# A change to a kernel

A Trainium2 kernel in raw Bass. Each change is traced through the code before it is run; then its result is given, and at the end why.

## The kernel

This version passes the check below. Parts that the changes do not touch are left out, as marked.

~~~python
import concourse.bass as bass
from concourse import mybir
from contextlib import ExitStack
P = 128
EPS = 1e-05
def macaron_kernel(nc, x, context, Wq, Wk, Wv, Wout, bout, gate_w, gate_b, expert_bias, w1, b1, w2, b2, out):
    fp32, f32r, i32, bf16, fp16 = (mybir.dt.float32, mybir.dt.float32r, mybir.dt.int32, mybir.dt.bfloat16,
                                   mybir.dt.float16)
    ALU = mybir.AluOpType
    ACT = mybir.ActivationFunctionType
    AX = mybir.AxisListType
    ds = bass.ds
    N = x.shape[0] * x.shape[1]
    D = x.shape[2]
    T = N // P
    KEYS = context.shape[0] * context.shape[1]
    KC = KEYS // P
    C = context.shape[2]
    H = Wq.shape[1] // D
    SCALE = float(D) ** -0.5
    SHARPEN = 1.5
    E, F = w1.shape[0], w1.shape[2]
    FC = F // P
    SLOTS = T + E - 1
    G = 4
    NG = T // G
    CH = 8
    NCH = T // CH
    HALF = T // 2
# ... lines 30 to 36 stand in the diff
    xs_rows = xs.rearrange("(p t) w -> p t w", t=T)
    x1 = nc.dram_tensor("x1_packed", [N + P, ROW], fp32, kind="Internal").ap()
    REGION = T + 1
# ... lines 40 to 42 left out
    ctx = ExitStack()
    with ctx:
        def sb(name, shape, dt, where=ctx):
            return where.enter_context(nc.sbuf_tensor(name, shape, dt))
        def sem(name):
            return ctx.enter_context(nc.semaphore(name))
        ROWS = sb("rows", [P, T, ROW], fp32)
        W1H = sb("w1_hi", [P, E, F], f32r)
        W1L = sb("w1_lo", [P, E, F], f32r)
        W2HL = sb("w2_hi_lo", [P, E, FC, 2, D], f32r)
        MH = sb("m_hi", [P, H, KEYS], f32r)
        ML = sb("m_lo", [P, H, KEYS], f32r)
        VWH = sb("vw_hi", [P, H, KC, D], f32r)
        VWL = sb("vw_lo", [P, H, KC, D], f32r)
        XNB = sb("xn_then_xnT_or_oT", [P, 2, G * P], fp32)
        XS = sb("slot_rows", [P, R, ROW], fp32)
        IDN = sb("ident", [P, P], fp32)
        BEFORE = sb("before", [P, P], bf16)
# ... lines 61 to 71 left out
        RS = sb("rstd", [P, G], fp32)
# ... lines 73 to 94 left out
        SU = sb("row_sum", [P, 4], fp32)
# ... lines 96 to 132 stand in the diff
            XTH = sb("slot_xT_hi", [P, 2, P], f32r, ffn)
            XTL = sb("slot_xT_lo", [P, 2, P], f32r, ffn)
            HB = sb("h", [P, 3, F], fp32, ffn)
# ... lines 136 to 139 left out
        with ExitStack() as att:
# ... lines 141 to 143 left out
            PTH = sb("probsT_hi", [P, 2, KC, G * P], f32r, att)
            PTL = sb("probsT_lo", [P, 2, KC, G * P], f32r, att)
        XN = XNB[:, 0, :].rearrange("p (g d) -> p g d", g=G)
# ... lines 147 to 153 stand in the diff
        x_in = [sem(f"x_in{k}") for k in range(NCH)]
        gate_in, small_in, bout_in, ctx_in = sem("gate_w_in"), sem("small_in"), sem("bout_in"), sem("ctx_in")
        attw_in = [sem(f"attw_in{k}") for k in range(2)]
        w_in = [sem(f"w1_then_w2_in{e}") for e in range(E)]
# ... lines 158 to 171 stand in the diff
        pick_step, picked, sums_ready = sem("pick_step"), sem("picked"), sem("sums_ready")
        rank0_ps, rank0_step, low_ready = sem("rank0_ps"), sem("rank0_step"), sem("onehot_low_ready")
        place_step, place_ready, place_ps, islot_ready = (sem("place_step"), sem("place_ready"), sem("place_ps"),
# ... lines 175 to 206 left out
        block = ctx.enter_context(nc.Block())
        HG = H * G
# ... lines 209 to 217 stand in the diff
        EARLY = (EARLY_GROUP + 1) * G - (E - 1)
        LATE = SLOTS - EARLY
        ROW_STEP, STAT_STEP, LOGIT_STEP, RANK_STEP = 1, 2, 4, 6
        EARLY_LINKS = 13
        def router_bank(g, step=0):
# ... lines 223 to 254 left out
        def fill_tails(eng, experts_):
            eng.wait_ge(tail_ready, 1)
            for e in experts_:
                row = register_of(eng, TAIL[0:1, e:e + 1], E * REGION * P - P)
# ... lines 259 to 307 stand in the diff
            sp.wait_ge(fill_ready, 1)
            sp.dma_start(slots[E * REGION * P:, :].rearrange("(j p) w -> p j w", p=P),
                         FILL[:, :].unsqueeze(1).to_broadcast([P, EMPTY, ROW])).then_inc(tail_filled, 16)
            sp.wait_ge(xs_out, 16 * NCH)
            sp.wait_ge(packed_ready, 1)
# ... lines 313 to 359 left out
        def _(pool):
# ... lines 361 to 375 left out
            pool.affine_select(out=BEFORE[:, :], in_=BEFORE[:, :], compare_op=ALU.is_ge, fill=1.0, base=0,
                               pattern=[[-1, P]], channel_multiplier=1)
            pool.iota(PREF[:, :], pattern=[[-1, E]], base=E, channel_multiplier=0,
# ... lines 379 to 385 stand in the diff
                          allow_small_or_imprecise_dtypes=True)
                pool.iota(BASER[:, :], pattern=[[REGION * P, E]], base=0, channel_multiplier=0,
# ... lines 388 to 392 left out
            for c in range(NCH):
                own = slice(CH * c, CH * c + CH)
                pool.wait_ge(x_ve, c + 1)
                apart(pool, pool_passed)
# ... lines 397 to 415 stand in the diff
                if j == 0:
                    pool.wait_ge(islot_ready, 1)
                    pool.wait_ge(xs_out, 16 * NCH)
# ... lines 419 to 431 left out
            def ln_power(job):
                pool.wait_ge(ln_ve, job + 1)
                apart(pool, pool_passed)
# ... lines 435 to 442 stand in the diff
                add_low(0, j)
                if j == CLOSE - 1:
                    ln_power(0)
            def x2_power(g):
                own = slice(G * g, G * g + G)
# ... lines 448 to 492 left out
        def _(act):
# ... lines 494 to 498 left out
            def xT_keep(q):
                act.wait_ge(x_T, q + 1)
                if q >= 2:
                    act.wait_ge(x_logits, q - 1)
                act.activation(XTC[q % 2], BK[XT_BANK[q % 2]][:, :], ACT.Copy).then_inc(xT_kept, 1)
# ... lines 504 to 508 left out
            def ww_evac(h):
                act.wait_ge(ww_ps, h + 1)
# ... lines 511 to 515 left out
            def products(h):
                act.wait_ge(m_ps, h + 1)
                act.activation(MH[:, h, :], BK[M_BANK[h]][:, :], ACT.Copy).then_inc(m_hi, 1)
# ... lines 519 to 541 stand in the diff
                .then_inc(ctxK_ready, 1)
            ww_evac(0)
            wT_evac(1)
            def head(h):
# ... lines 546 to 559 stand in the diff
                    act.wait_ge(ln_T, job)
                for i in tiles_:
                    last = act.activation(XN[:, i, :], ROWS[:, G * job + i, 0:D], ACT.Identity, bias=SH[:, i:i + 1],
                                          scale=RS[:, i:i + 1])
                if i == G - 1:
                    last.then_inc(ln_xn, 1)
            def ln_keep(job, bank):
                act.wait_ge(ln_T, job + 1)
                act.activation(AXH[:, job % 2, :], BK[bank][:, :], ACT.Copy).then_inc(xT_hi, 1)
            def experts(r):
# ... lines 570 to 576 left out
                def step(m):
# ... lines 578 to 584 left out
                    if live(m, 3):
                        j = m - 3
# ... lines 587 to 594 stand in the diff
                        if m >= 2:
                            act.wait_ge(s_h, SLOTS * r + m - 1)
                        act.activation(XTH[:, m % 2, :], BK[m % 2][:, 0:P], ACT.Copy).then_inc(s_xhi, 1)
                    if live(m, -1):
# ... lines 599 to 606 stand in the diff
                    if r == 0 and m == SLOTS + 2:
# ... lines 608 to 656 left out
        def _(dve):
            v = nc.vector
            def x_stats(c):
                dve.wait_ge(x_in[c], 16)
                if c:
                    dve.wait_ge(x_agg, c)
                for i in range(CH):
                    last = v.bn_stats(BN0[:, i, :], ROWS[:, CH * c + i, 0:D])
                last.then_inc(x_bn, 1)
            def x_moments(c):
                dve.wait_ge(x_bn, c + 1)
                for i in range(CH):
                    last = v.bn_aggr(ROWS[:, CH * c + i, SHIFT:SHIFT + 2], BN0[:, i, :])
                last.then_inc(x_agg, 1)
                dve.wait_ge(x_agg, c + 1)
                own = ROWS[:, CH * c:CH * c + CH, RSTD]
                v.tensor_scalar(own, own, EPS, None, ALU.add).then_inc(x_ve, 1)
# ... lines 674 to 676 left out
            def x_shift_of(c):
                dve.wait_ge(x_rstd, c + 1)
                shift_of(slice(CH * c, CH * c + CH)).then_inc(x_shift, 1)
            def gate_weights():
                dve.wait_ge(gate_in, 16)
                v.tensor_reduce(GM[:, 0:1], GWR[:, :], AX.X, ALU.add).then_inc(gw_step, 1)
                dve.wait_ge(gw_step, 1)
                v.tensor_scalar(GM[:, 1:2], GM[:, 0:1], -1.0 / D, None, ALU.mult).then_inc(gw_step, 1)
                dve.wait_ge(gw_step, 2)
                v.tensor_scalar(GWR[:, :], GWR[:, :], GM[:, 1:2], 1.0, ALU.add, ALU.mult).then_inc(gw_step, 1)
            def gate_biases():
# ... lines 688 to 694 stand in the diff
                own = slice(HALF * hf, HALF * hf + HALF)
                wide = lambda b: b[:, :].unsqueeze(1).to_broadcast([P, HALF, E])
                over = lambda b: b.unsqueeze(2).to_broadcast([P, HALF, E])
# ... lines 698 to 700 left out
                dve.wait_ge(x_logits, NCH * (hf + 1))
                dve.wait_ge(x_rstd, 2 * (hf + 1))
                v.tensor_tensor(lg, logits, over(ROWS[:, own, RSTD]), ALU.mult).then_inc(pick_step, 1)
# ... lines 704 to 712 left out
                v.tensor_reduce(MX0[:, :], lg, AX.X, ALU.max).then_inc(pick_step, 1)
                dve.wait_ge(pick_step, done + 6)
                v.tensor_tensor(chosen, lg, over(MX0[:, :]), ALU.is_equal).then_inc(picked, 1)
# ... lines 716 to 719 left out
            def split_ranks(hf):
                own = slice(HALF * hf, HALF * hf + HALF)
# ... lines 722 to 730 stand in the diff
                v.tensor_scalar(RNI[:, 1, :], RNI[:, 0, :], P - 1, None, ALU.bitwise_and).then_inc(rank0_step, 1)
                dve.wait_ge(rank0_step, done + 4)
                v.tensor_copy(LOF[:, own], RNI[:, 1, :]).then_inc(rank0_step, 1)
# ... lines 734 to 744 stand in the diff
                dve.wait_ge(step, count[0])
            tiles_of, ends, starts, spare = (CNT[:, i, :] for i in range(4))
            per_tile = lambda a, n=SLOTS: a.unsqueeze(1).to_broadcast([P, n, E])
            table_count = [[0], [0]]
            def count_tiles(r, total, first, i):
                step, count = table_step[r], table_count[r]
# ... lines 751 to 759 left out
            def experts_of_tiles():
                step, count = table_step[0], table_count[0]
                link(v.tensor_tensor(SEL[:, :, :], per_tile(ends), TIDX[:, :].unsqueeze(2).to_broadcast([P, SLOTS, E]),
                                     ALU.is_le), step, count)
                link(v.tensor_reduce(ETF[:, :], SEL[:, :, :], AX.X, ALU.add), step, count)
                v.tensor_scalar(ET[:, :], ETF[:, :], float(E - 1), None, ALU.min).then_inc(routed, 1)
# ... lines 766 to 768 left out
            def places():
# ... lines 770 to 773 left out
                step, count = table_step[0], table_count[0]
# ... lines 775 to 798 stand in the diff
                link(v.tensor_scalar(spare, tiles_of, float(P), None, ALU.mult), step, count)
                link(v.tensor_tensor(spare, spare, total0, ALU.subtract), step, count)
# ... lines 801 to 805 left out
                v.tensor_scalar(DOFF[:, :], ETF[:, :], float(N), None, ALU.min).then_inc(packed_ready, 1)
            def blocks(first, n, i, after_):
                step, count = table_step[1], table_count[1]
                own = slice(first, first + n)
# ... lines 810 to 842 left out
            def late_table(i):
                step, count = table_step[1], table_count[1]
                if i == 0:
                    dve.wait_ge(total_ps, 3)
                    v.tensor_tensor(TAIL[:, :], total1, BASER[:, :], ALU.add).then_inc(tail_ready, 1)
# ... lines 848 to 853 left out
                elif i == 5:
                    link(v.tensor_scalar(spare, tiles_of, -1.0, float(REGION), ALU.mult, ALU.add), step, count)
                elif i == 6:
# ... lines 857 to 862 stand in the diff
                    .then_inc(m_lo, 1)
                dve.wait_ge(vw_hi, h + 1)
                v.tensor_tensor(VWL[:, h, :, :].rearrange("p c d -> p (c d)"), BK[VW_BANK[h]][:, :],
# ... lines 866 to 879 stand in the diff
                .then_inc(ctx_mean, 1)
            pick_rows(0)
# ... lines 882 to 906 stand in the diff
# ... lines 907 to 927 left out
            def xT_low(job, bank, cols):
                dve.wait_ge(xT_hi, job + 1)
                last = v.tensor_tensor(AXL[:, job % 2, cols], BK[bank][:, cols], AXH[:, job % 2, cols].bitcast(fp32),
                                       ALU.subtract)
                if cols.stop == G * P:
# ... lines 933 to 938 stand in the diff
# ... lines 939 to 952 left out
                    if live(m, 5):
# ... lines 954 to 959 left out
                        if j >= CLOSE:
                            dve.wait_ge(s_yhi, SLOTS * r + j + 1)
                            v.tensor_tensor(row, row, YT[:, j % 2, :], ALU.add).then_inc(s_close, 1)
                    if live(m, 3):
                        j = m - 3
                        dve.wait_ge(s_hhi, SLOTS * r + j + 1)
                        v.scalar_tensor_tensor(out=HTL[:, j % 2, :], in0=BK[4 + j % 2][:, :], scalar=0.0,
                                               in1=HTH[:, j % 2, :].bitcast(fp32), op0=ALU.max,
                                               op1=ALU.subtract).then_inc(s_hlo, 1)
                    if live(m, 0):
# ... lines 970 to 977 stand in the diff
# ... lines 978 to 1129 left out
        def _(pe):
            def x_transposes(q):
                pe.wait_ge(x_in[q // 2], 16)
                if q >= 2:
                    pe.wait_ge(xT_kept, q - 1)
                for i in range(G):
                    last = pe.transpose(BK[XT_BANK[q % 2]][:, i * P:(i + 1) * P], ROWS[:, G * q + i, 0:D], IDN[:, :])
                last.then_inc(x_T, 1)
            def keep_clock():
                pe.matmul(BK[WW_BANK][:, 2 * D:4 * D].rearrange("p (a q) -> p a q", a=2), ONES[:, :],
                          ONES[:, :].unsqueeze(1).to_broadcast([P, 2, P]), start=True, stop=True)
            def x_gate(q):
                pe.wait_ge(xT_kept, q + 1)
                out_ = BK[LOGIT_BANK[q // G]]
                for i in range(G):
                    at = LOGITS + (G * (q % G) + i) * E
                    last = pe.matmul(out_[:, at:at + E], XTC[q % 2][:, i * P:(i + 1) * P], GWT[:, :],
                                     start=True, stop=True)
                    if i % 2:
                        keep_clock()
                last.then_inc(x_logits, 1)
            def ranks0(hf):
                pe.wait_ge(picked, hf + 1)
                out_ = BK[LOGIT_BANK[hf]][:, RANKS0:RANKS0 + E * HALF].rearrange("p (t e) -> p t e", e=E)
                own = OHA[:, HALF * hf:HALF * hf + HALF, :]
                pe.matmul(out_, BEFORE[:, :], own, start=True, stop=False)
                if hf:
                    pe.wait_ge(sums_ready, 1)
                    pe.matmul(out_, ONES[:, :], SUMS[:, 0, :].unsqueeze(1).to_broadcast([P, HALF, E]),
                              start=False, stop=False)
                for i in range(HALF - 1):
                    last = pe.matmul(out_[:, i + 1:HALF, :], ONES[:, :],
                                     own[:, i:i + 1, :].to_broadcast([P, HALF - 1 - i, E]),
                                     start=False, stop=(i == HALF - 2))
                last.then_inc(rank0_ps, 1)
            def totals0():
                pe.wait_ge(sums_ready, 2)
                pe.wait_ge(rank0_step, 1)
# ... lines 1168 to 1171 left out
            def slot_rows(c):
                pe.wait_ge(low_ready, c + 1)
# ... lines 1174 to 1180 stand in the diff
                pe.matmul(out_, wh, mh, start=start, stop=False)
                pe.matmul(out_, wh, ml, start=False, stop=False)
                return pe.matmul(out_, wl, mh, start=False, stop=stop)
            def xn_transposes(job, bank):
                pe.wait_ge(ln_xn, job + 1)
                for i in range(G):
                    last = pe.transpose(BK[bank][:, i * P:(i + 1) * P], XN[:, i, :], IDN[:, :])
                last.then_inc(ln_T, 1)
# ... lines 1189 to 1206 stand in the diff
                        pe.wait_ge(routed, 3)
                    if live(m, 1):
                        e1 = expert(pe, m - 1)
                    if live(m, 3):
                        j = m - 3
                        pe.wait_ge(s_hb, SLOTS * r + j + 1)
                        for c in range(FC):
                            last = pe.transpose(BK[4 + j % 2][:, c * P:(c + 1) * P], HB[:, j % 3, c * P:(c + 1) * P],
# ... lines 1215 to 1221 stand in the diff
                        pe.wait_ge(s_hlo, SLOTS * r + j + 1)
# ... lines 1223 to 1232 left out
                        last_group(m)
# ... lines 1234 to 1246 stand in the diff
                tiles(step, 4)
            def last_group(m):
# ... lines 1249 to 1267 left out
                if m == RANK_STEP:
# ... lines 1269 to 1318 stand in the diff
                last.then_inc(vw_ps, 1)
            def head_rest(h):
                head_products(h)
                if h + 1 < H:
                    head_weights(h + 1)
                if h + 2 < H:
                    head_transposes(h + 2)
# ... lines 1326 to 1343 stand in the diff
            def slot(n):
# ... lines 1345 to 1449 left out
~~~

## The check

Each version is built for the chip and then run in the instruction-level simulator with its race detector on. The run must end, and the outputs must be finite and agree with the reference within bounds. A version can fail by a data race, a semaphore race, a deadlock, NaN or inf, wrong values, a read of memory that it has not written, or a refusal by the build. The simulator fills memory that was never written with NaN and refuses most reads of bytes that still belong to an earlier tile. The race detector takes semaphore waits and drains, with what follows from them, as order. Queue order serves between TensorE's matmuls and transposes, except in the row-tile case below; on another engine it does not order a compute instruction's write after an earlier compute instruction's read, whatever the distance. It also counts as data races, when nothing orders them, two engines on one PSUM bank and 32-partition quadrant, reads included; two matmuls from different row tiles of one tiling mode into one bank and quadrant; and two Pool instructions in which different Q7 cores both read or both write the same 16 partitions, the cores being counted from each operand's start partition. A wait on an engine's compute instruction covers its earlier compute instructions. Most reads of SBUF or PSUM bytes last written under another tensor's name are refused, padding included.

## Change 1, to the kernel above

~~~diff
--- before.py
+++ after.py
@@ -30,7 +30,7 @@
     ROW = D + 3
     SHIFT, RSTD, ID = D, D + 1, D + 2
     R = 12
-    WR = 4
+    SIDE = 4
     x_rows = x.rearrange("b n d -> (b n) d").rearrange("(p t) d -> p t d", t=T)
     out_rows = out.rearrange("b n d -> (b n) d")
     xs = nc.dram_tensor("x_stats", [N, ROW], fp32, kind="Internal").ap()
@@ -96,37 +96,32 @@
         RI = sb("row_inv", [P, 4], fp32)
         with ExitStack() as prep:
             sb("b1_place", [P, E, F], fp32, prep)
-            GWR = sb("gate_w", [E, D], fp32, prep)
             GM = sb("gate_w_mean", [E, 2], fp32, prep)
             GB = sb("gate_b", [P, E], fp32, prep)
             EB = sb("expert_bias", [P, E], fp32, prep)
-            BN0 = sb("bn_first", [P, CH, 6], fp32, prep)
             OHA = sb("onehot_first", [P, T, E], bf16, prep)
             SUMS = sb("onehot_sums", [P, 2, E], bf16, prep)
             LG0 = sb("logits_first", [P, HALF, E], fp32, prep)
             MX0 = sb("row_max_first", [P, HALF], fp32, prep)
-            WRK0 = sb("route_work_first", [P, HALF, E], fp32, prep)
             RANK = sb("rank", [P, HALF], fp32, prep)
             RNI = sb("rank_int", [P, 2, HALF], i32, prep)
-            LOF = sb("rank_low", [P, T], fp32, prep)
+            LOF = sb("rank_low", [P, T], fp16, prep)
             HIF = sb("rank_high_rows", [P, T], fp32, prep)
             SWT = sb("start_by_tile", [P, T, E], fp32, prep)
-            SIDX = sb("slot_of_row", [P, T], fp32, prep)
+            SIDF = sb("first_slot_of_row", [P, T], fp32, prep)
+            SIDX = sb("slot_of_row", [P, T], fp16, prep)
             IOT = sb("iota_h", [P, P], fp16, prep)
-            VAL = sb("row_code", [P, T], fp32, prep)
+            VALF = sb("row_number", [P, T], fp32, prep)
+            VAL = sb("row_code", [P, T], fp16, prep)
             OHLX = sb("onehot_low_rest", [P, CH, P], fp16, prep)
             ISF = sb("row_of_slot_f", [P, 3, SLOTS], fp32, prep)
-            CTX = sb("ctx", [P, KC, C], fp32, prep)
+            FULL = sb("ctx_then_products", [P, 2, KEYS], fp32, prep)
             CM = sb("ctx_mean", [C, 2], fp32, prep)
-            WRAW = sb("w_raw", [P, WR, F], fp32, prep)
-            WQR = sb("wq", [P, H // 2, D], fp32, prep)
-            WKR = sb("wk", [C, H // 2, D], fp32, prep)
-            WVR = sb("wv", [C, H // 2, D], fp32, prep)
-            WOR = sb("wout", [P, H // 2, D], fp32, prep)
             CTXT = sb("ctxT", [C, KEYS], fp32, prep)
             CTXK = sb("ctxT_sharp", [C, KEYS], fp32, prep)
             WT = sb("wqT_wkT_wvT", [P, P + 2 * C], fp32, prep)
             WW = sb("wk_wqT_and_wv_wout", [C, 2, D], fp32, prep)
+            WRAW = sb("w_raw", [P, E, F], fp32, prep)
         with ExitStack() as ffn:
             B1 = sb("b1", [P, E, F], fp32, ffn)
             XSN = sb("slot_xn", [P, 2, D], fp32, ffn)
@@ -147,7 +142,14 @@
         XNT = XNB[:, 1, :]
         B2S = [XNB[:, :, :].rearrange("p s (g d) -> p (s g) d", d=D), B2[:, :, :]]
         XTC = [XNB[:, k, :] for k in range(2)]
-        OHS = [a.bitcast(fp16)[:, 0:CH * SLOTS].rearrange("p (t j) -> p t j", t=CH) for a in XTC]
+        OHS = [XNB[:, :, :].rearrange("p s q -> p (s q)").bitcast(fp16)[:, c * CH * SLOTS:(c + 1) * CH * SLOTS]
+               .rearrange("p (t j) -> p t j", t=CH) for c in range(NCH)]
+        CTX = FULL[:, 0, 0:KC * C].rearrange("p (k c) -> p k c", k=KC)
+        GWR = FULL[0:E, 1, 0:D]
+        BN0 = FULL[:, 1, D:D + CH * 6].rearrange("p (i s) -> p i s", i=CH)
+        heads_at = W2HL[:, E // 2:E, :, :, :].rearrange("p e c s d -> p (e c s d)").bitcast(fp32)
+        WQR, WKR, WVR, WOR = (heads_at[0:n, k * H * D:(k + 1) * H * D].rearrange("p (h q) -> p h q", h=H)
+                              for k, n in enumerate((P, C, C, P)))
         OHL = [XS[:, :, :].rearrange("p r w -> p (r w)").bitcast(fp16)[:, c * CH * P:(c + 1) * CH * P]
                .rearrange("p (t q) -> p t q", t=CH) for c in range(NCH - 1)] + [OHLX[:, :, :]]
         BK = [ctx.enter_context(nc.psum_tensor(f"bank{i}", [P, 512], fp32)) for i in range(8)]
@@ -158,14 +160,15 @@
         xs_out = sem("x_stats_out")
         memsets, consts_ready, fill_ready = sem("memsets"), sem("consts_ready"), sem("fill_ready")
         gw_step, gate_ps, gate_ready = sem("gate_bias_and_weights"), sem("gate_ps"), sem("gate_ready")
-        w_split, w1_lo, w2_lo = sem("w_split"), sem("w1_lo_summed"), sem("w2_lo_summed")
+        w1_hi, w1_lo, w2_hi, w2_lo = sem("w1_hi"), sem("w1_lo"), sem("w2_hi"), sem("w2_lo")
         ctxT_ps, ctxT_ready, ctx_mean, ctxK_ready = (sem("ctxT_ps"), sem("ctxT_ready"), sem("ctx_mean_ready"),
                                                     sem("ctxT_sharp_ready"))
         wT_ps, wT_ready, ww_ps, ww_ready = sem("wT_ps"), sem("wT_ready"), sem("ww_ps"), sem("ww_ready")
         m_ps, vw_ps = sem("m_ps"), sem("vw_ps")
         m_hi, m_lo = sem("m_hi"), sem("m_lo")
         vw_hi, vw_lo = sem("vw_hi"), sem("vw_lo")
-        pool_passed, dve_passed = sem("pool_passed"), sem("dve_passed")
+        head_kept, head_low = sem("m_then_vw_kept"), sem("m_then_vw_lo_by_pool")
+        pool_passed = sem("pool_passed")
         x_bn, x_agg, x_ve, x_rstd, x_shift = (sem("x_bn"), sem("x_mean_var"), sem("x_var_eps"), sem("x_rstd"),
                                               sem("x_shift"))
         x_T, xT_kept, x_logits = sem("x_T"), sem("xT_kept"), sem("x_logits")
@@ -209,9 +212,9 @@
         UNITS = NG * HG
         LAG_T, LAG_AV = 3, 8
         XT_BANK, LOGIT_BANK, WT_BANK, WW_BANK = [0, 1], [2, 3], 4, 5
-        M_BANK = [6, 1, 6, 1, 6, 6, 6, 6]
-        VW_BANK = [7, 0, 7, 0, 7, 7, 7, 7]
-        FIRST_TAIL = H - 2
+        M_BANK = [6, 1, 6, 1, 6, 1, 6, 6]
+        VW_BANK = [7, 0, 7, 0, 7, 0, 7, 7]
+        LAST = H - 1
         LOGITS, RANKS0, RANKS, TOTALS = 0, P, 0, 64
         TOTAL_BANK, PLACE_BANK, RANK_BANK = 2, 3, 7
         EARLY_GROUP = NG - 3
@@ -259,49 +262,46 @@
                 eng.dma_start(slots[ds(row, P), :], FILL[:, :]).then_inc(tail_filled, 16)
         def apart(eng, passed):
             eng.sem_inc(passed, 1)
-        def users_before(bank, h):
-            return max([k + 1 for k in range(h) if bank[k] == bank[h]], default=0)
+        def wait_bank(eng, bank, h, which, low):
+            before = [k for k in range(h) if bank[k] == bank[h]]
+            if before and before[-1] < SIDE:
+                eng.wait_ge(head_kept, 2 * before[-1] + which)
+            elif before:
+                eng.wait_ge(low, before[-1] - SIDE + 1)
         @block.sync
         def _(sp):
             def load_x(c):
                 sp.dma_start(ROWS[:, CH * c:CH * c + CH, 0:D], x_rows[:, CH * c:CH * c + CH, :]).then_inc(x_in[c], 16)
-            def load_w(i):
-                e = i % E
-                if i >= WR:
-                    sp.wait_ge(w_split, i - WR + 1)
-                if i < E:
-                    sp.dma_start(WRAW[:, i % WR, :], w1[e]).then_inc(w_in[e], 16)
-                else:
-                    sp.dma_start(WRAW[:, i % WR, :].rearrange("p (c d) -> p c d", c=FC),
-                                 w2[e].rearrange("(c p) d -> p c d", p=P)).then_inc(w_in[e], 16)
+            def load_w1(e):
+                sp.dma_start(WRAW[:, e, :], w1[e]).then_inc(w_in[e], 16)
+            def load_w2(e):
+                sp.wait_ge(w1_lo, e + 1)
+                sp.dma_start(WRAW[:, e, :].rearrange("p (c d) -> p c d", c=FC),
+                             w2[e].rearrange("(c p) d -> p c d", p=P)).then_inc(w_in[e], 16)
             def load_b1():
                 sp.dma_start(B1[:, :, :], b1.partition_broadcast(P)).then_inc(b1_in, 16)
             def load_b2(r):
                 sp.dma_start(B2S[r], b2.partition_broadcast(P)).then_inc(b2_in, 16)
             def load_heads(k):
                 hs = slice(H // 2 * k, H // 2 * (k + 1))
-                if k:
-                    sp.wait_ge(wT_ps, H // 2 * k)
-                    sp.wait_ge(ww_ps, H // 2 * k)
-                sp.dma_start(WQR[:, :, :], Wq.rearrange("d (h q) -> d h q", h=H)[:, hs, :]).then_inc(attw_in[k], 16)
-                sp.dma_start(WKR[:, :, :], Wk.rearrange("c (h q) -> c h q", h=H)[:, hs, :]).then_inc(attw_in[k], 16)
-                sp.dma_start(WVR[:, :, :], Wv.rearrange("c (h q) -> c h q", h=H)[:, hs, :]).then_inc(attw_in[k], 16)
-                sp.dma_start(WOR[:, :, :], Wout.rearrange("(h p) q -> p h q", h=H)[:, hs, :]).then_inc(attw_in[k], 16)
+                sp.dma_start(WQR[:, hs, :], Wq.rearrange("d (h q) -> d h q", h=H)[:, hs, :]).then_inc(attw_in[k], 16)
+                sp.dma_start(WKR[:, hs, :], Wk.rearrange("c (h q) -> c h q", h=H)[:, hs, :]).then_inc(attw_in[k], 16)
+                sp.dma_start(WVR[:, hs, :], Wv.rearrange("c (h q) -> c h q", h=H)[:, hs, :]).then_inc(attw_in[k], 16)
+                sp.dma_start(WOR[:, hs, :], Wout.rearrange("(h p) q -> p h q", h=H)[:, hs, :]).then_inc(attw_in[k], 16)
             def store_stats(c):
                 sp.wait_ge(x_shift, c + 1)
                 sp.dma_start(xs_rows[:, CH * c:CH * c + CH, :], ROWS[:, CH * c:CH * c + CH, :]).then_inc(xs_out, 16)
             for c in range(NCH):
                 load_x(c)
             load_heads(0)
-            for i in range(WR):
-                load_w(i)
-            load_b1()
+            for e in range(E):
+                load_w1(e)
+            load_heads(1)
             for c in range(NCH):
                 store_stats(c)
-                load_w(WR + c)
-            load_heads(1)
-            for i in range(E, 2 * E):
-                load_w(i)
+            load_b1()
+            for e in range(E):
+                load_w2(e)
             sp.wait_ge(place_ps, NCH)
             load_b2(0)
             sp.dma_start(BO[:, :], bout.rearrange("(d a) -> d a", a=1)).then_inc(bout_in, 16)
@@ -379,7 +379,7 @@
                       allow_small_or_imprecise_dtypes=True)
             pool.iota(IOT[:, :], pattern=[[1, P]], base=0, channel_multiplier=0,
                       allow_small_or_imprecise_dtypes=True)
-            pool.iota(VAL[:, :], pattern=[[1, T]], base=-N // 2, channel_multiplier=T,
+            pool.iota(VALF[:, :], pattern=[[1, T]], base=-N // 2, channel_multiplier=T,
                       allow_small_or_imprecise_dtypes=True).then_inc(consts_ready, 1)
             def consts_of_second_routing():
                 pool.iota(BASE[:, :, :], pattern=[[REGION, E], [0, G]], base=0, channel_multiplier=0,
@@ -397,19 +397,16 @@
                 pool.tensor_tensor(ROWS[:, own, RSTD], ROWS[:, own, RSTD], NHALF[:, :], ALU.pow).then_inc(x_rstd, 1)
                 if c == 0:
                     consts_of_second_routing()
-            def w1_low(k):
-                pool.wait_ge(w_split, 2 * k + 2)
+            def head(h):
+                pool.wait_ge(head_kept, 2 * h + 1)
                 apart(pool, pool_passed)
-                pool.dma_start(W1L[:, 2 * k:2 * k + 2, :], w1[2 * k:2 * k + 2].rearrange("e d f -> d e f"),
-                               accum_op=ALU.add).then_inc(w1_lo, 16)
-            def w2_low(k):
-                pool.wait_ge(w_split, E + 2 * k + 2)
-                apart(pool, pool_passed)
-                pool.dma_start(W2HL[:, 2 * k:2 * k + 2, :, 1, :],
-                               w2[2 * k:2 * k + 2].rearrange("e (c p) d -> p e c d", p=P),
-                               accum_op=ALU.add).then_inc(w2_lo, 16)
-            for k in range(E // 2):
-                w1_low(k)
+                pool.tensor_tensor(ML[:, h, :], FULL[:, 0, :], MH[:, h, :].bitcast(fp32), ALU.subtract).then_inc(head_low, 1)
+                pool.wait_ge(head_kept, 2 * h + 2)
+                pool.tensor_tensor(VWL[:, h, :, :].rearrange("p c d -> p (c d)"), FULL[:, 1, :],
+                                   VWH[:, h, :, :].rearrange("p c d -> p (c d)").bitcast(fp32), ALU.subtract)\
+                    .then_inc(head_low, 1)
+            for h in range(SIDE):
+                head(h)
             def gather(j):
                 if j >= SLOTS:
                     return
@@ -435,8 +432,6 @@
                 pool.tensor_tensor(RS[:, :], VE[:, :], NHALF[:, 0:G], ALU.pow).then_inc(ln_rstd, 1)
             LEAD = 7
             for j in range(LEAD):
-                if j < E // 2:
-                    w2_low(j)
                 gather(j)
             for j in range(SLOTS):
                 gather(j + LEAD)
@@ -519,23 +514,26 @@
                 act.wait_ge(vw_ps, h + 1)
                 act.activation(VWH[:, h, :, :].rearrange("p c d -> p (c d)"), BK[VW_BANK[h]][:, :], ACT.Copy)\
                     .then_inc(vw_hi, 1)
-            def split(i):
-                e = i % E
-                act.wait_ge(w_in[e], 16 * (i // E + 1))
-                raw = WRAW[:, i % WR, :]
-                if i < E:
-                    act.activation(W1H[:, e, :], raw, ACT.Copy)
-                    act.activation(W1L[:, e, :], raw, ACT.Copy, scale=-1.0).then_inc(w_split, 1)
-                else:
-                    raw = raw.rearrange("p (c d) -> p c d", c=FC)
-                    act.activation(W2HL[:, e, :, 0, :], raw, ACT.Copy)
-                    act.activation(W2HL[:, e, :, 1, :], raw, ACT.Copy, scale=-1.0).then_inc(w_split, 1)
+            def keep(h):
+                if h:
+                    act.wait_ge(head_low, 2 * h)
+                act.activation(FULL[:, 0, :], BK[M_BANK[h]][:, :], ACT.Copy).then_inc(head_kept, 1)
+                act.activation(FULL[:, 1, :], BK[VW_BANK[h]][:, :], ACT.Copy).then_inc(head_kept, 1)
+            def w1_high(e):
+                act.wait_ge(w_in[e], 16)
+                act.activation(W1H[:, e, :], WRAW[:, e, :], ACT.Copy).then_inc(w1_hi, 1)
+            def w2_high(e):
+                act.wait_ge(w_in[e], 32)
+                act.activation(W2HL[:, e, :, 0, :], WRAW[:, e, :].rearrange("p (c d) -> p c d", c=FC), ACT.Copy)\
+                    .then_inc(w2_hi, 1)
             act.wait_ge(consts_ready, 2)
             act.activation(SU[:, :], IDN[:, 0:4], ACT.Copy)
-            for q in range(2 * NCH):
+            for q in range(6):
                 xT_keep(q)
             act.wait_ge(ctxT_ps, 1)
             act.activation(CTXT[:, :], BK[M_BANK[0]][0:C, :], ACT.Copy, accum_out=CM[:, 0:1]).then_inc(ctxT_ready, 1)
+            xT_keep(6)
+            xT_keep(7)
             wT_evac(0)
             act.wait_ge(ctx_mean, 1)
             act.activation(CTXK[:, :], CTXT[:, :], ACT.Identity, bias=CM[:, 1:2], scale=SHARPEN * SCALE)\
@@ -546,14 +544,18 @@
                 products(h)
                 if h + 1 < H:
                     ww_evac(h + 1)
+                if h < SIDE:
+                    keep(h)
                 if h + 2 < H:
                     wT_evac(h + 2)
-            SPLITS = [2, 7, 12, 2 * E]
-            for h in range(FIRST_TAIL):
+            for h in range(LAST):
                 head(h)
-                if h < len(SPLITS):
-                    for i in range(SPLITS[h - 1] if h else 0, SPLITS[h]):
-                        split(i)
+                if h < SIDE:
+                    w1_high(2 * h)
+                    w1_high(2 * h + 1)
+                elif h < SIDE + 2:
+                    w2_high(2 * (h - SIDE))
+                    w2_high(2 * (h - SIDE) + 1)
             def ln_norm(job, tiles_):
                 act.wait_ge(ln_shift, job + 1)
                 if job:
@@ -587,8 +589,6 @@
                         act.wait_ge(s_hT, SLOTS * r + j + 1)
                         if j >= 2:
                             act.wait_ge(s_y, SLOTS * r + j - 1)
-                        elif j == 0 and r == 0:
-                            act.wait_ge(w_split, 2 * E)
                         act.activation(HTH[:, j % 2, :], BK[4 + j % 2][:, :], ACT.Relu).then_inc(s_hhi, 1)
                     if live(m, 0):
                         act.wait_ge(s_xT, SLOTS * r + m + 1)
@@ -599,8 +599,13 @@
                         slot_norm(m + 1)
                     if r == 1 and m == STAT_STEP:
                         x2T_evac(NG - 1)
-                    if r == 0 and FIRST_TAIL + m < H:
-                        head(FIRST_TAIL + m)
+                    if r == 0 and m == 1:
+                        head(LAST)
+                    if r == 0 and 0 < m < 3:
+                        act.wait_ge(wT_ps, H)
+                        act.wait_ge(ww_ps, H)
+                        w2_high(2 * m + 2)
+                        w2_high(2 * m + 3)
                     if r == 0 and m == SLOTS + 1:
                         act.wait_ge(s_xb, SLOTS)
                         ln_norm(0, range(G // 2, G))
@@ -688,7 +693,7 @@
                 dve.wait_ge(small_in, 32)
                 v.tensor_tensor(GBEB[:, :], GB[:, :], EB[:, :], ALU.add).then_inc(gw_step, 1)
                 dve.wait_ge(consts_ready, 4)
-                v.scalar_tensor_tensor(out=VAL[:, :], in0=VAL[:, :], scalar=0.0, in1=VAL[:, :], op0=ALU.is_ge,
+                v.scalar_tensor_tensor(out=VAL[:, :], in0=VALF[:, :], scalar=0.0, in1=VALF[:, :], op0=ALU.is_ge,
                                        op1=ALU.add).then_inc(gw_step, 1)
                 dve.wait_ge(gw_step, 5)
             def pick_rows(hf):
@@ -722,9 +727,9 @@
                 done = 5 * hf
                 dve.wait_ge(rank0_ps, hf + 1)
                 counted = BK[LOGIT_BANK[hf]][:, RANKS0:RANKS0 + E * HALF].rearrange("p (t e) -> p t e", e=E)
-                v.tensor_tensor(WRK0[:, :, :], counted, OHA[:, own, :], ALU.mult).then_inc(rank0_step, 1)
+                v.tensor_tensor(LG0[:, :, :], counted, OHA[:, own, :], ALU.mult).then_inc(rank0_step, 1)
                 dve.wait_ge(rank0_step, done + 1)
-                v.tensor_reduce(RANK[:, :], WRK0[:, :, :], AX.X, ALU.add).then_inc(rank0_step, 1)
+                v.tensor_reduce(RANK[:, :], LG0[:, :, :], AX.X, ALU.add).then_inc(rank0_step, 1)
                 dve.wait_ge(rank0_step, done + 2)
                 v.tensor_copy(RNI[:, 0, :], RANK[:, :]).then_inc(rank0_step, 1)
                 dve.wait_ge(rank0_step, done + 3)
@@ -734,11 +739,9 @@
                 dve.wait_ge(rank0_step, done + 5)
                 v.tensor_tensor(HIF[:, own], RANK[:, :], LOF[:, own], ALU.subtract)
             def low_onehots(c):
-                for i in range(CH):
-                    t = CH * c + i
-                    last = v.tensor_scalar(OHL[c][:, i, :], IOT[:, :], LOF[:, t:t + 1], VAL[:, t:t + 1],
-                                           ALU.is_equal, ALU.mult)
-                last.then_inc(low_ready, 1)
+                v.tensor_tensor(OHL[c], IOT[:, :].unsqueeze(1).to_broadcast([P, CH, P]),
+                                LOF[:, CH * c:CH * c + CH].unsqueeze(2).to_broadcast([P, CH, P]),
+                                ALU.is_equal).then_inc(low_ready, 1)
             def link(ins, step, count):
                 count[0] += 1
                 ins.then_inc(step, 1)
@@ -775,24 +778,25 @@
                 link(v.tensor_tensor(starts, ends, tiles_of, ALU.subtract), step, count)
                 link(v.tensor_tensor(SWT[:, :, :], OHA[:, :, :], starts.unsqueeze(1).to_broadcast([P, T, E]), ALU.mult),
                      step, count)
-                link(v.tensor_reduce(SIDX[:, :], SWT[:, :, :], AX.X, ALU.add), step, count)
-                link(v.scalar_tensor_tensor(out=SIDX[:, :], in0=HIF[:, :], scalar=1.0 / P, in1=SIDX[:, :],
+                link(v.tensor_reduce(SIDF[:, :], SWT[:, :, :], AX.X, ALU.add), step, count)
+                link(v.scalar_tensor_tensor(out=SIDX[:, :], in0=HIF[:, :], scalar=1.0 / P, in1=SIDF[:, :],
                                             op0=ALU.mult, op1=ALU.add), step, count)
             def slot_onehots(c):
-                if c >= 2:
-                    dve.wait_ge(place_ps, c - 1)
-                v.tensor_tensor(OHS[c % 2], IOT[:, 0:SLOTS].unsqueeze(1).to_broadcast([P, CH, SLOTS]),
-                                SIDX[:, CH * c:CH * c + CH].unsqueeze(2).to_broadcast([P, CH, SLOTS]),
-                                ALU.is_equal).then_inc(place_ready, 1)
+                own = slice(CH * c, CH * c + CH)
+                over = lambda b: b[:, own].unsqueeze(2).to_broadcast([P, CH, SLOTS])
+                v.tensor_tensor(OHS[c], IOT[:, 0:SLOTS].unsqueeze(1).to_broadcast([P, CH, SLOTS]), over(SIDX),
+                                ALU.is_equal).then_inc(place_step, 1)
+                dve.wait_ge(place_step, c + 1)
+                v.tensor_tensor(OHS[c], OHS[c], over(VAL), ALU.mult).then_inc(place_ready, 1)
             def rows_of_slots():
                 dve.wait_ge(place_ps, NCH)
                 code = BK[PLACE_BANK][:, 0:SLOTS]
                 empty, below, row = (ISF[:, i, :] for i in range(3))
                 v.tensor_scalar(empty, code, 0.0, float(N), ALU.is_equal, ALU.mult).then_inc(place_step, 1)
                 v.tensor_scalar(below, code, 0.0, float(N // 2 - 1), ALU.is_lt, ALU.add).then_inc(place_step, 1)
-                dve.wait_ge(place_step, 2)
+                dve.wait_ge(place_step, NCH + 2)
                 v.tensor_tensor(row, code, below, ALU.add).then_inc(place_step, 1)
-                dve.wait_ge(place_step, 3)
+                dve.wait_ge(place_step, NCH + 3)
                 v.tensor_tensor(ISLOT[:, :], row, empty, ALU.add).then_inc(islot_ready, 1)
             def packed_rows():
                 step, count = table_step[0], table_count[0]
@@ -857,6 +861,14 @@
                     link(v.tensor_tensor(spare, spare, starts, ALU.add), step, count)
                 else:
                     blocks(EARLY, LATE, i - 7, DONE[:, 0:1])
+            def w1_low(e):
+                dve.wait_ge(w1_hi, e + 1)
+                v.tensor_tensor(W1L[:, e, :], WRAW[:, e, :], W1H[:, e, :].bitcast(fp32), ALU.subtract)\
+                    .then_inc(w1_lo, 1)
+            def w2_low(e):
+                dve.wait_ge(w2_hi, e + 1)
+                v.tensor_tensor(W2HL[:, e, :, 1, :], WRAW[:, e, :].rearrange("p (c d) -> p c d", c=FC),
+                                W2HL[:, e, :, 0, :].bitcast(fp32), ALU.subtract).then_inc(w2_lo, 1)
             def head(h):
                 dve.wait_ge(m_hi, h + 1)
                 v.tensor_tensor(ML[:, h, :], BK[M_BANK[h]][:, :], MH[:, h, :].bitcast(fp32), ALU.subtract)\
@@ -866,14 +878,13 @@
                                 VWH[:, h, :, :].rearrange("p c d -> p (c d)").bitcast(fp32), ALU.subtract)\
                     .then_inc(vw_lo, 1)
             gate_weights()
-            x_stats(0)
-            x_moments(0)
             dve.wait_ge(gate_ps, 1)
             v.tensor_copy(GWT[:, :], BK[VW_BANK[0]][:, 0:E]).then_inc(gate_ready, 1)
-            for c in range(1, NCH):
+            for c in range(NCH):
                 x_stats(c)
                 x_moments(c)
-                x_shift_of(c - 1)
+                if c:
+                    x_shift_of(c - 1)
             gate_biases()
             dve.wait_ge(ctxT_ready, 1)
             v.tensor_scalar(CM[:, 1:2], CM[:, 0:1], -(SHARPEN - 1.0) * SCALE / KEYS, None, ALU.mult)\
@@ -882,25 +893,21 @@
             x_shift_of(NCH - 1)
             pick_rows(1)
             split_ranks(0)
-            head(0)
             split_ranks(1)
             places()
-            low_onehots(0)
-            low_onehots(1)
-            slot_onehots(0)
-            slot_onehots(1)
-            head(1)
-            low_onehots(2)
-            slot_onehots(2)
-            low_onehots(3)
-            slot_onehots(3)
-            head(2)
+            for c in range(NCH):
+                low_onehots(c)
+                slot_onehots(c)
+            experts_of_tiles()
             rows_of_slots()
-            experts_of_tiles()
-            head(3)
+            head(SIDE)
+            for e in range(E):
+                w1_low(e)
             packed_rows()
-            for h in range(4, FIRST_TAIL):
+            for h in range(SIDE + 1, LAST):
                 head(h)
+            w2_low(0)
+            w2_low(1)
             def ln_stats(job, tiles_):
                 for i in tiles_:
                     last = v.bn_stats(BN[0][:, i, :], ROWS[:, G * job + i, 0:D])
@@ -933,6 +940,8 @@
                     last.then_inc(xT_lo, 1)
             def experts(r):
                 def step(m):
+                    if r == 0 and m == 2:
+                        dve.wait_ge(head_low, 2 * SIDE)
                     if m == 2:
                         dve.wait_ge(b2_in, 16 * (r + 1))
                         v.tensor_scalar(B2S[r], B2S[r], 0.5, None, ALU.mult).then_inc(bias_half, 1)
@@ -970,8 +979,11 @@
                         dve.wait_ge(s_xhi, SLOTS * r + m + 1)
                         v.tensor_tensor(XTL[:, m % 2, :], BK[m % 2][:, 0:P], XTH[:, m % 2, :].bitcast(fp32),
                                         ALU.subtract).then_inc(s_xlo, 1)
-                    if r == 0 and FIRST_TAIL + m < H:
-                        head(FIRST_TAIL + m)
+                    if r == 0 and m == 1:
+                        head(LAST)
+                    if r == 0 and m in (0, 2, 3):
+                        w2_low(2 * m + 2 if m == 0 else 2 * m)
+                        w2_low(2 * m + 3 if m == 0 else 2 * m + 1)
                     if r == 1:
                         last_group(m)
                     if r == 0 and m == SLOTS - 2:
@@ -1174,7 +1186,7 @@
                 pe.wait_ge(place_ready, c + 1)
                 for i in range(CH):
                     t = CH * c + i
-                    last = pe.matmul(BK[PLACE_BANK][:, 0:SLOTS], OHL[c][:, i, :], OHS[c % 2][:, i, :],
+                    last = pe.matmul(BK[PLACE_BANK][:, 0:SLOTS], OHL[c][:, i, :], OHS[c][:, i, :],
                                      start=(t == 0), stop=(t == T - 1))
                 last.then_inc(place_ps, 1)
             def three(out_, wh, wl, mh, ml, start, stop):
@@ -1189,18 +1201,19 @@
             def experts(r):
                 def step(m):
                     if r == 0 and m == 0:
-                        pe.wait_ge(m_lo, 4)
-                        pe.wait_ge(vw_lo, 4)
+                        pe.wait_ge(vw_lo, 6 - SIDE)
                         pe.wait_ge(routed, 1)
                     if r == 0 and m == 1:
+                        pe.wait_ge(m_lo, 6 - SIDE)
                         pe.wait_ge(packed_ready, 1)
-                        pe.wait_ge(w1_lo, 16 * (E // 2))
+                        pe.wait_ge(w1_lo, E)
                     if r == 0 and m == 3:
                         pe.wait_ge(wT_ready, H)
                         pe.wait_ge(ww_ready, H)
                     if r == 0 and m == 4:
-                        pe.wait_ge(m_lo, H)
-                        pe.wait_ge(vw_lo, H)
+                        pe.wait_ge(m_lo, H - SIDE)
+                        pe.wait_ge(vw_lo, H - SIDE)
+                        pe.wait_ge(head_low, 2 * SIDE)
                     if r == 1 and m == 5:
                         pe.wait_ge(ranked, NG - 1)
                     if r == 1 and m == EARLY + 1:
@@ -1215,7 +1228,7 @@
                                                 IDN[:, :])
                         last.then_inc(s_hT, 1)
                     if m == 4 and r == 0:
-                        pe.wait_ge(w2_lo, 16 * (E // 2))
+                        pe.wait_ge(w2_lo, E)
                     if live(m, 4):
                         j = m - 4
                         e = expert(pe, j)
@@ -1234,13 +1247,13 @@
                     if live(m, 0):
                         pe.wait_ge(s_xn, SLOTS * r + m + 1)
                         pe.transpose(BK[m % 2][:, 0:P], XSN[:, m % 2, :], IDN[:, :]).then_inc(s_xT, 1)
+                    if r == 0 and m == 1:
+                        head_rest(LAST)
                     if live(m, 1):
                         j = m - 1
                         pe.wait_ge(s_xlo, SLOTS * r + j + 1)
                         three(BK[2 + j % 2][:, :].unsqueeze(1), XTH[:, j % 2, :], XTL[:, j % 2, :],
                               W1H[:, ds(e1, 1), :], W1L[:, ds(e1, 1), :], True, True).then_inc(s_h, 1)
-                    if r == 0 and FIRST_TAIL + m < H:
-                        head_rest(FIRST_TAIL + m)
                     if r == 0 and m == SLOTS + 2:
                         pe.wait_ge(xn_first, 1)
                         xn_transposes(0, 1)
@@ -1269,50 +1282,49 @@
                     totals1()
                     ranks(g)
             pe.wait_ge(consts_ready, 1)
-            for _ in range(20):
+            for _ in range(12):
                 keep_clock()
             pe.wait_ge(consts_ready, 2)
+            pe.wait_ge(gw_step, 3)
+            pe.transpose(BK[VW_BANK[0]][:, 0:E], GWR[:, :], IDN[0:E, 0:E]).then_inc(gate_ps, 1)
+            for _ in range(8):
+                keep_clock()
             x_transposes(0)
             x_transposes(1)
-            for _ in range(3):
-                keep_clock()
-            pe.wait_ge(gw_step, 3)
-            pe.transpose(BK[VW_BANK[0]][:, 0:E], GWR[:, :], IDN[0:E, 0:E]).then_inc(gate_ps, 1)
-            for _ in range(3):
-                keep_clock()
             pe.wait_ge(gate_ready, 1)
-            for q in range(0, 2 * NCH, 2):
+            x_gate(0)
+            x_gate(1)
+            x_transposes(2)
+            x_transposes(3)
+            for q in range(2, 2 * NCH):
                 x_gate(q)
-                x_gate(q + 1)
                 if q + 2 < 2 * NCH:
                     x_transposes(q + 2)
-                    x_transposes(q + 3)
-            pe.wait_ge(ctx_in, 16)
-            for c in range(KC):
-                last = pe.transpose(BK[M_BANK[0]][0:C, c * P:(c + 1) * P], CTX[:, c, :], IDN[:, :])
-            last.then_inc(ctxT_ps, 1)
+                if q == 4:
+                    pe.wait_ge(ctx_in, 16)
+                    for c in range(KC):
+                        last = pe.transpose(BK[M_BANK[0]][0:C, c * P:(c + 1) * P], CTX[:, c, :], IDN[:, :])
+                    last.then_inc(ctxT_ps, 1)
             def head_transposes(h):
                 if h % (H // 2) == 0:
                     pe.wait_ge(attw_in[2 * h // H], 16 * 4)
                 if h:
                     pe.wait_ge(wT_ready, h)
-                pe.transpose(BK[WT_BANK][:, 0:P], WQR[:, h % (H // 2), :], IDN[:, :])
-                pe.transpose(BK[WT_BANK][:, P:P + C], WKR[:, h % (H // 2), :], IDN[0:C, 0:C])
-                pe.transpose(BK[WT_BANK][:, P + C:P + 2 * C], WVR[:, h % (H // 2), :], IDN[0:C, 0:C]).then_inc(wT_ps, 1)
+                pe.transpose(BK[WT_BANK][:, 0:P], WQR[:, h, :], IDN[:, :])
+                pe.transpose(BK[WT_BANK][:, P:P + C], WKR[:, h, :], IDN[0:C, 0:C])
+                pe.transpose(BK[WT_BANK][:, P + C:P + 2 * C], WVR[:, h, :], IDN[0:C, 0:C]).then_inc(wT_ps, 1)
             def head_weights(h):
                 pe.wait_ge(wT_ready, h + 1)
                 if h:
                     pe.wait_ge(ww_ready, h)
                 pe.matmul(BK[WW_BANK][0:C, 0:D], WT[:, P:P + C], WT[:, 0:P], start=True, stop=True)
-                pe.matmul(BK[WW_BANK][0:C, D:2 * D], WT[:, P + C:P + 2 * C], WOR[:, h % (H // 2), :], start=True, stop=True)\
+                pe.matmul(BK[WW_BANK][0:C, D:2 * D], WT[:, P + C:P + 2 * C], WOR[:, h, :], start=True, stop=True)\
                     .then_inc(ww_ps, 1)
             def head_products(h):
                 pe.wait_ge(ww_ready, h + 1)
-                if users_before(M_BANK, h):
-                    pe.wait_ge(m_lo, users_before(M_BANK, h))
+                wait_bank(pe, M_BANK, h, 1, m_lo)
                 pe.matmul(BK[M_BANK[h]][:, :], WW[:, 0, :], CTXK[:, :], start=True, stop=True).then_inc(m_ps, 1)
-                if users_before(VW_BANK, h):
-                    pe.wait_ge(vw_lo, users_before(VW_BANK, h))
+                wait_bank(pe, VW_BANK, h, 2, vw_lo)
                 for c in range(KC):
                     last = pe.matmul(BK[VW_BANK[h]][:, c * D:(c + 1) * D], CTXT[:, c * P:(c + 1) * P], WW[:, 1, :],
                                      start=True, stop=True)
@@ -1326,18 +1338,17 @@
             head_transposes(0)
             head_weights(0)
             head_transposes(1)
+            ranks0(0)
             pe.wait_ge(ctxK_ready, 1)
-            for h in range(FIRST_TAIL):
+            for h in range(LAST):
                 head_rest(h)
                 if h == 0:
-                    ranks0(0)
-                if h == 1:
                     ranks0(1)
                     totals0()
                 if h == 2:
                     slot_rows(0)
+                if h == 3:
                     slot_rows(1)
-                if h == 3:
                     slot_rows(2)
                     slot_rows(3)
             experts(0)
~~~

### Trace

1. Hunks, in order.
- `SIDE = 4` replaces `WR`.
- prep: `GWR`, `BN0`, `CTX`, `WRK0` and the four head-weight tensors go; `FULL`, `SIDF`, `VALF` and an eight-slot `WRAW` come; `LOF`, `SIDX`, `VAL` become fp16.
- Views: `OHS` gets four parts of `XNB`; `CTX`, `GWR`, `BN0` lie in `FULL`; `WQR..WOR` in the second half of `W2HL`.
- Semaphores: `w1_hi`, `w2_hi`, `head_kept`, `head_low` come; `w_split`, `dve_passed` go.
- Banks: `M_BANK[5]=1`, `VW_BANK[5]=0`; `wait_bank`; `LAST = 7`.
- SP: loads reordered. Pool: the accumulating DMAs go, `head(h)` subtracts for heads 0 to 3.
- ACT: `keep`, `w1_high`, `w2_high`; `xT_keep(6)`, `(7)` after the context copy; the `w_split` wait before `HTH` goes.
- DVE: `VAL` moves from `OHL` to `OHS`, `LG0` replaces `WRK0`, `w1_low`, `w2_low`, new order.
- PE: new order, thresholds, head 7 at m = 1.

2. Sizes. The code implies E = H = 8, D = 128, F = KEYS = 512, T = 32, SLOTS = 39. `heads_at` has 4·4·2·128 = 4096 words; four views need 4·8·128 = 4096. `OHS` needs 4·8·39 = 1248 fp16 of 2048. In `FULL`, `BN0` ends at word 176 of 512, beside `GWR` at 0 to 127, and `CTX` fits its half. No view overlaps another in use.

3. Does SBUF still fit? Prep loses 8192 bytes of head weights and about 2.2 KB of small tensors, and gains 8192 in `WRAW`, 4096 in `FULL` and 256: about +1.9 KB. The pool's size is the maximum over prep, ffn and att, and lines 61 to 94, 136 to 139 and 141 to 143 are left out. No total can be formed; `PTH` and `PTL` alone take 32 KB of att, so prep need not be the peak. A small risk remains.

4. First PE trips. GWR's transpose waits `gw_step` 3, and DVE copies it after `gate_ps`. `x_gate(0)`, `x_gate(1)`, `x_transposes(2)`, `(3)`; then q = 4 does `x_gate(4)`, `x_transposes(6)` and the context. ACT, meanwhile, has run `xT_keep(5)`, which needs `x_T` 6 (issued at q = 3) and `x_logits` 4. Then it waits `ctxT_ps`, and `xT_keep(6)` needs `x_logits` 5, already issued. PE's `x_gate(5)` needs `xT_kept` 6, before the context copy on ACT. No cycle.

5. Can `keep(0)` overwrite `GWR`, `BN0` or `CTX` in use? ACT passed `ctx_mean` first. That DVE instruction follows every `bn_aggr` and the `gate_ps` wait, and itself waited `ctxT_ready`, after PE read `CTX`. All three readers are ordered.

6. The `FULL` ring. `keep(h)` waits `head_low` 2h; Pool waits `head_kept` 2h+1 and 2h+2, which also cover the earlier `MH` and `VWH` writes on ACT. h = 0: no wait, then 1, 2; h = 3: `head_low` 6, then 7, 8. Operands are all SBUF, so Pool may read them; both instructions start at partition 0, hence each core stays in its own partitions.

7. Banks of heads. `wait_bank` for head 2: previous 0, `head_kept` 1 or 2. Head 5 (bank 1, previous 3): 7 and 8. Head 6 (previous 4): `m_lo` 1. Head 7 (previous 6): 3. DVE runs heads 4, 5, 6 before the experts, so 3 is reached, and head 7 makes H−SIDE = 4. At m = 0 bank 0 needs `vw_lo` 2, at m = 1 bank 1 needs `m_lo` 2: heads 4 and 5. At m = 4 PE waits 4, 4 and `head_low` 8. The PSUM collision rule of the Trainium skill, bank by quadrant with reads included, is respected.

8. A deadlock through head 7? At m = 1 PE does the slot transpose, then `head_rest(7)`. ACT at m = 1 needs `s_xT` 2, already issued, then `m_ps` 8; DVE needs `s_xhi` 2, then `m_hi` 8. PE's products wait only earlier things. It advances.

9. Weights. SP loads eight `w1`; ACT `w1_high` in heads 0 to 3; DVE `head(4)`, then `w1_low(0..7)`. ACT after head 4 waits `w_in` 32, which follows `w1_lo` 1; DVE needs only head 4 and `w1_hi` for that. `w2_high` runs 0 to 3, then 4, 5 at m = 1 and 6, 7 at m = 2. `w2_low` runs 0, 1, then 2, 3 at m = 0, 4, 5 at m = 2, 6, 7 at m = 3. PE waits 8 at m = 4. Every index appears once.

10. Is `heads_at` still read when `w2_high(4)` writes? ACT waits `wT_ps` 8 and `ww_ps` 8, the last readers of `WQR/WKR/WVR` and `WOR`. The removed waits in `load_heads(1)` are not needed: `hs` picks separate bytes.

11. Row placement. `VALF` holds −2048 to 2047; `VAL` adds one to non-negatives, so up to ±2048, exact in fp16. `LOF` is below 128, `SIDX` below 39. `SIDX` gets its fp16 from an elementwise instruction; the reduce writes fp32 `SIDF`. Moving the code to the other matmul operand keeps the sum. `place_step` counts 4 in `slot_onehots`, then 6 and 7, as awaited. `OHS` writes follow `x_logits` 8 in `pick_rows(1)`, hence the last `XTC` read; `load_b2(0)` waits `place_ps` 4.

12. Does `LG0` in `split_ranks(0)` overwrite a read by `pick_rows(1)`? The last read is the `is_equal` with `picked`. Lines 716 to 719 are left out; making `SUMS` from that half's one-hots would need `picked` 2. Before `split_ranks(1)`, `rank0_step` 5 covers the reduce of `LG0`. Unproven by print for the first half, though likely ordered.

13. ffn bytes over prep. After the B1 area prep holds: smalls to about 5.8 KB, `FULL` to 9.9, `CTXT`, `CTXK`, `WT`, `WW` to 16.3, `WRAW` to 32.7. ffn: `XSN`, `XTH`, `XTL` to 3072, `HB` 3072 to 9216, then the rest. The first three lie on tensors last read before `islot_ready`, which gates the gathers. `HB` reaches `FULL`; the new `dve.wait_ge(head_low, 2 * SIDE)` at m = 2 orders Pool's reads, provided DVE writes `HB` (those lines are left out).

14. Without the `w_split` wait, does `HTH` or `HTL` hit live `WRAW`? The first writes come at m = 3 through `s_hb` and `s_hT`, after `w2_low(0..3)` on DVE and `head_products(7)` on PE. Slots 4 to 7 begin near 24 KB; two 4 KB tensors and a few more after 9216 end before that, as far as the shapes tell.

15. Other order. `experts_of_tiles` before `rows_of_slots` keeps the `link` count. `ranks0(0)` before `ctxK_ready` waits `picked` 1, independent of heads. `totals0` waits `rank0_step` 1 before reusing bank 2; `slot_rows(0)` follows DVE's bank 3 reads by `low_ready`.

16. Weighing: no certain fault is found. The riskiest new access is `HB` over `FULL` while Pool still reads it, closed by `dve.wait_ge(head_low, 2 * SIDE)`. What remains is the space total and the unseen wait on `picked`. The forecast is a pass.

Verdict before the run: it passes the check (chance of passing: 77 in 100).

### Result

The version passed the check. It also gave the right result on a Trainium2 chip.

## Why change 1 passed

A near version failed with a data race:

~~~text
RaceCondition: Single-core race (core 0)
WRITE(h) without proper synchronization with prior op READ(ctx_then_products) which is Pool instruction #36, but this WRITE is only synchronized with Pool instructions through #35.
Prior Instruction I-815 :  PL TensorTensor out=[dt.float32r@m_lo_set+1536:[[4096, 128], [1, 512]]] in=[dt.float32@ctx_then_products_set:[[1024, 128], [1, 512]], dt.float32@m_hi_set+1536:[[4096, 128], [1, 512]]] op=AluOpType.subtract  update:S[m_then_vw_lo_by_pool]++1
[cut]
~~~

From that version to this one:

~~~diff
--- before.py
+++ after.py
@@ -941,4 +941,6 @@
             def experts(r):
                 def step(m):
+                    if r == 0 and m == 2:
+                        dve.wait_ge(head_low, 2 * SIDE)
                     if m == 2:
                         dve.wait_ge(b2_in, 16 * (r + 1))
~~~

The easiest break is the reuse of prep bytes by `HB`. From the printed shapes, the prep tensors before `FULL` total 5756 bytes after `b1_place`, so `FULL` covers about 5.8 to 9.9 KB. `XSN`, `XTH` and `XTL` take 3072 bytes after `B1`, so `HB` covers 3072 to 9216; its slot 1 lies partly and its slot 2 wholly on `FULL`.

Pool now reads `FULL` in `head(h)`. The only other printed wait on those reads that comes in time is ACT's `head_low` in `keep`; for h = 3 it is 6, which ends with head 2's second subtract. That fits the message: Pool is ordered "only ... through #35". Its #36 writes `m_lo_set+1536`, which is head 3 (3 × 512), and reads `ctx_then_products`; the unordered write is to `h`.

The added `dve.wait_ge(head_low, 2 * SIDE)` at m = 2 waits for 8, all eight Pool subtracts. The writer of `HB` is on left-out lines; the wait sits on DVE, so it is likely DVE. The deciding rule comes from the code's layout, the check and the message: a write needs a semaphore-derived order after an earlier read on another engine. The Trainium skill agrees that engines run in parallel and synchronize only through semaphores.

The reuse of the head banks holds by `wait_bank`, and the `FULL` ring by `keep`'s wait. The version also gave the right result on a chip.

The trace in hindsight. Step 13 decided it: it put `HB` over `FULL` and named the wait on 2 × `SIDE` = 8, and the near version failed there when that wait was missing. Step 3's rounded sizes do not agree with each other: 4096 + 256 bytes less its 2.2 KB is about +2.1 KB, not +1.9, and the true loss depends on the unprinted `C`. Recounted: `FULL` 4096 bytes, `HB` 3 × 2048, `head_low` 6 for `keep(3)`, bank waits 7 and 8 for head 5, 1 for head 6 and 3 for head 7.

Step 3's open space total is settled by the build. Step 12's unseen wait on `picked`, a guess from left-out lines, is settled as far as the race detector goes. Steps 13 and 14 rest on the unprinted value of `C`, on the writer of `HB` and on the unseen `HTH` and `HTL` shapes.

To carry over. When a change gives another engine the job of reading a scratch tensor that later shares its bytes with a new tensor, lay out the bytes and check that the later writer waits for that engine's last read. A ring's own wait stops one round short of it.
